# A change to a kernel

A Trainium2 kernel in Tile for eight cores. Each change is traced through the code before it is run; then its result is given, and at the end why.

## The inputs

From the reference program:

~~~python
kernel_name = 'mk_audio_tower_d1_tok_audfeat1024_r4_675259'
~~~

The reference program's inputs, by name, type and shape, before any split over the cores:

~~~text
x: bfloat16 [8, 750, 256]
L0_tok_W: bfloat16 [256, 768]
L0_tok_b: bfloat16 [256]
L0_attn_Wk: bfloat16 [256, 256]
L0_attn_Wq: bfloat16 [256, 256]
L0_attn_Wv: bfloat16 [256, 256]
L0_attn_Wp: bfloat16 [256, 256]
L0_attn_bp: bfloat16 [256]
L0_ffn_w1: bfloat16 [4, 256, 1024]
L0_ffn_b1: bfloat16 [4, 1024]
L0_ffn_w2: bfloat16 [4, 1024, 256]
L0_ffn_b2: bfloat16 [4, 256]
L0_ffn_wr: bfloat16 [256, 4]
L0_ffn_br: bfloat16 [4]
~~~

## The kernel

This version passes the check below.

~~~python
import numpy as np
import ml_dtypes
import concourse.bass as bass
import concourse.tile as tile
from concourse import mybir
from concourse.libnrt import PhysicalAddress, get_dma_mask_from_physical, logical_to_physical_core_id
BF = mybir.dt.bfloat16
F32 = mybir.dt.float32
ACT = mybir.ActivationFunctionType
ALU = mybir.AluOpType
AX = mybir.AxisListType
ENG = mybir.EngineType
T = 744
TS = [128, 128, 128, 128, 128, 104]
Q0 = [0, 384]
QN = [384, 360]
EXP_SET = "natural_log_exp_and_others"
GELU_SET = "gelu_and_others"
def input_shard_spec():
    return {"x": (("core_a", "core_b", "hbm"), None, None)}
def _consts():
    ident = np.eye(128, dtype=np.float32)
    mix = np.zeros((3, 128, 128), np.float32)
    onesp = np.zeros((3, 128, 128), np.float32)
    for k in range(3):
        for a in range(4):
            for b in range(4):
                if a != b:
                    mix[k, 32 * a, 32 * b + k] = 1.0
        for b in range(4):
            onesp[k, 0:4, 32 * b + k] = 1.0
    row0 = np.zeros((128, 128), np.float32)
    row0[0, :] = 1.0
    return np.concatenate([ident, row0, *mix, *onesp], axis=1).astype(ml_dtypes.bfloat16)
def _cf():
    p = np.arange(128)
    even = ((p % 32) < 16).astype(np.float32)
    tri = np.zeros((4, 4), np.float32)
    for e in range(4):
        for j in range(e):
            tri[e, j] = 1.0
    eps = np.full((128, 1), 1e-5, np.float32)
    hm = (p[:, None] // 16 == np.arange(8)[None, :]).astype(np.float32)
    return np.concatenate(
        [even[:, None], 1 - even[:, None], np.tile(tri.reshape(1, 16), (128, 1)), eps, hm], axis=1
    ).astype(np.float32)
def kernel(tc, ins, outs):
    nc = tc.nc
    out = outs[0]
    x = ins["x"]
    V, S, G, PE = nc.vector, nc.scalar, nc.gpsimd, nc.tensor
    cdram = nc.inline_tensor(_consts(), name="kconst_bf")
    cfdram = nc.inline_tensor(_cf(), name="kconst_f")
    with (
        tc.sbuf_pool(name="per", bufs=1) as per,
        tc.sbuf_pool(name="work", bufs=2) as work,
        tc.sbuf_pool(name="pp", bufs=3) as pp,
        tc.psum_pool(name="psS", bufs=2) as psS,
        tc.psum_pool(name="psO", bufs=1) as psO,
        tc.psum_pool(name="psM", bufs=1) as psM,
        tc.psum_pool(name="psF", bufs=2) as psF,
    ):
        cb = per.tile([128, 8, 128], BF, name="cb")
        cf = per.tile([128, 27], F32, name="cf")
        xs = per.tile([128, 6, 256], BF, name="xs")
        tw = per.tile([128, 2, 768], BF, name="tw")
        aw = per.tile([128, 4, 2, 256], BF, name="aw")
        w1 = [per.tile([128, 2, 1024], BF, name=f"w1_{e}") for e in range(4)]
        w2 = [per.tile([128, 8, 256], BF, name=f"w2_{e}") for e in range(4)]
        b1r = per.tile([32, 128], BF, name="b1r")
        b2r = per.tile([4, 256], BF, name="b2r")
        wr = per.tile([128, 2, 4], BF, name="wr")
        bb = per.tile([128, 2, 256], BF, name="bb")
        brb = per.tile([128, 4], BF, name="brb")
        xT = [per.tile([128, 2, 512], BF, name="xTa"), per.tile([128, 2, 384], BF, name="xTb")]
        twT = per.tile([128, 6, 256], BF, name="twT")
        awT = [per.tile([128, 2, 256], BF, name=f"awT{i}") for i in range(4)]
        h = [per.tile([128, 256], F32, name=f"h{i}") for i in range(6)]
        h2 = [per.tile([128, 256], F32, name=f"hr{i}") for i in range(6)]
        lgs = [per.tile([128, 3, 4], F32, name=f"lgs{i}") for i in range(2)]
        sels = [per.tile([128, 3, 4], F32, name=f"sels{i}") for i in range(2)]
        anchor = [per.tile([128, 1], F32, name=f"anc{i}") for i in range(2)]
        hn = [per.tile([128, 3, 256], BF, name=f"hn{i}") for i in range(2)]
        hnT = [per.tile([128, 2, 384], BF, name=f"hnT{i}") for i in range(2)]
        qT = [per.tile([128, 2, 384], BF, name=f"qT{i}") for i in range(2)]
        kT = [per.tile([128, 2, 2, 384], BF, name=f"kT{i}") for i in range(2)]
        v1 = [per.tile([128, 3, 16, 17], BF, name=f"v1_{i}") for i in range(2)]
        b1c = per.tile([128, 32], F32, name="b1c")
        gpad = per.tile([128, 32], BF, name="gpad")
        cg = per.tile([128, 256], BF, name="cg")
        dmat = per.tile([128, 3, 256], BF, name="dmat")
        y = [per.tile([128, 3, 256], BF, name=f"y{i}") for i in range(2)]
        yT = [per.tile([128, 2, 384], BF, name=f"yT{i}") for i in range(2)]
        xnT = [per.tile([128, 2, 384], BF, name=f"xnT{i}") for i in range(2)]
        gt = [per.tile([128, 3, 4], F32, name=f"gt{i}") for i in range(2)]
        gp = [per.tile([128, 4, 32], BF, name=f"gp{i}") for i in range(2)]
        ot = [per.tile([128, 3, 256], BF, name=f"ot{i}") for i in range(2)]
        hT = [[per.tile([128, 8, 384], BF, name=f"hT{e}")] for e in range(4)]
        rcs = [per.tile([128, 2, 3, 8, 1], F32, name=f"rc{i}") for i in range(2)]
        flag = [per.tile([1, 1], mybir.dt.int32, name=f"flag{i}") for i in range(2)]
        every = per.tile([128, 8, 6, 256], BF, name="every")
        warm = per.tile([128, 512], BF, name="warm")
        V.memset(warm[:], 0.0)
        nc.sync.dma_start(xs[:, 0:2, :], x[0, 0:256, :].rearrange("(t p) d -> p t d", p=128))
        nc.scalar.dma_start(cb[:, 0:2, :], cdram[:, 0:256].rearrange("p (k c) -> p k c", c=128))
        nc.sync.dma_start(xs[:, 2:4, :], x[0, 256:512, :].rearrange("(t p) d -> p t d", p=128))
        nc.scalar.dma_start(tw[:], ins["L0_tok_W"][:, :].rearrange("(c p) d -> p c d", p=128))
        for i, n in ((0, "Wq"), (1, "Wk"), (2, "Wv"), (3, "Wp")):
            nc.sync.dma_start(aw[:, i, :, :], ins["L0_attn_" + n][:, :].rearrange("(c p) d -> p c d", p=128))
        V.memset(bb[:], 0.0)
        G.dma_start(cf[:], cfdram[:, :])
        nc.sync.dma_start(bb[0:1, 0, :], ins["L0_tok_b"][:].unsqueeze(0))
        nc.sync.dma_start(xs[:, 4, :], x[0, 512:640, :])
        nc.sync.dma_start(xs[0:110, 5, :], x[0, 640:750, :])
        nc.sync.dma_start(bb[0:1, 1, :], ins["L0_attn_bp"][:].unsqueeze(0))
        nc.sync.dma_start(b1r[:], ins["L0_ffn_b1"][:, :].rearrange("e (m p) -> (e m) p", p=128))
        nc.sync.dma_start(wr[:], ins["L0_ffn_wr"][:, :].rearrange("(c p) e -> p c e", p=128))
        nc.sync.dma_start(brb[:], ins["L0_ffn_br"][:].unsqueeze(0).broadcast_to([128, 4]))
        for e in range(4):
            nc.sync.dma_start(w1[e][:], ins["L0_ffn_w1"][e, :, :].rearrange("(c p) h -> p c h", p=128))
        nc.sync.dma_start(b2r[:], ins["L0_ffn_b2"][:, :])
        nc.sync.dma_start(cb[:, 2:8, :], cdram[:, 256:1024].rearrange("p (k c) -> p k c", c=128))
        for e in range(4):
            nc.sync.dma_start(w2[e][:], ins["L0_ffn_w2"][e, :, :].rearrange("(m p) d -> p m d", p=128))
        ident = cb[:, 0, :]
        row0 = cb[:, 1, :]
        onesc = per.tile([128, 1], BF, name="onesc")
        V.memset(onesc[:], 1.0)
        V.memset(v1[0][:, :, :, 16:17], 1.0)
        V.memset(v1[1][:, :, :, 16:17], 1.0)
        G.memset(cg[:], 0.0)
        G.memset(gp[0][:], 0.0)
        G.memset(gp[1][:], 0.0)
        G.memset(ot[1][:, 2, :], 0.0)
        V.memset(rcs[0][:], 1.0)
        V.memset(rcs[1][:], 1.0)
        man = tc.manual_schedule(engines={ENG.Activation})
        man.__enter__()
        S.preload_act_table_set(EXP_SET)
        def big(dt=F32, n=512):
            return psS.tile([128, 2, n], dt, name="S", tag="S")
        def misc(shape, dt=F32):
            return psM.tile(shape, dt, name="m", tag="m")
        def fbank(shape, dt=F32):
            return psF.tile(shape, dt, name="f", tag="f")
        def xpose_x(g):
            tl = range(0, 4) if g == 0 else range(4, 6)
            p = big(BF, 1024) if g == 0 else misc([128, 2, 256], BF)
            for c in range(2):
                for k, i in enumerate(tl):
                    n = 128 if i < 5 else 110
                    PE.transpose(p[:, c, k * 128:k * 128 + n], xs[0:n, i, c * 128:(c + 1) * 128], ident[0:n, 0:n])
            w = 512 if g == 0 else 238
            if g == 0:
                V.tensor_copy(xT[0][:, 0, :], p[:, 0, 0:w])
                S.copy(xT[0][:, 1, :], p[:, 1, 0:w])
            else:
                V.tensor_copy(xT[1][:, :, 0:128], xT[0][:, :, 384:512])
                V.tensor_copy(xT[1][:, :, 128:128 + w], p[:, :, 0:w])
        def xpose_tw():
            p = big(BF, 1024)
            for o in range(2):
                for k in range(6):
                    PE.transpose(p[:, o, k * 128:(k + 1) * 128], tw[:, o, k * 128:(k + 1) * 128], ident)
            V.tensor_copy(twT[:, :, 0:128], p[:, 0, 0:768].rearrange("p (k o) -> p k o", k=6))
            S.copy(twT[:, :, 128:256], p[:, 1, 0:768].rearrange("p (k o) -> p k o", k=6))
        def xpose_aw(w0, e0, e1):
            p = big(BF, 1024)
            for m in range(2):
                for o in range(2):
                    for c in range(2):
                        PE.transpose(p[:, m, (c * 2 + o) * 128:(c * 2 + o + 1) * 128], aw[:, w0 + m, o, c * 128:(c + 1) * 128], ident)
            for m, e in ((0, e0), (1, e1)):
                dst, src = awT[w0 + m][:].rearrange("p c q -> p (c q)"), p[:, m, 0:512]
                if e == "v":
                    V.tensor_copy(dst, src)
                else:
                    S.copy(dst, src)
        def conv(hf, w):
            st = work.tile([128, 3, 6], F32, name="st")
            mv = work.tile([128, 3, 2], F32, name="mv")
            rs = work.tile([128, 3], F32, name="rs")
            if hf == 1:
                V.memset(mv[:], 1.0)
            for k in range(3):
                n = TS[3 * hf + k]
                hk = h[3 * hf + k]
                p = fbank([128, 256])
                pk = p[0:n, :]
                PE.matmul(pk, row0[:, 0:n], bb[:, 0, :], start=True, stop=False)
                for j in range(3):
                    for c in range(2):
                        t0 = k * 128 + 3 * j
                        PE.matmul(pk, xT[hf][:, c, t0:t0 + n], twT[:, j * 2 + c, :], start=False, stop=(j == 2 and c == 1))
                V.bn_stats(st[0:n, k, :], pk)
                if hf == 0:
                    S.copy(hk[0:n, :], pk)
                else:
                    V.tensor_copy(hk[0:n, :], pk)
                V.bn_aggr(mv[0:n, k, :], st[0:n, k, :])
            S.activation(rs[:], mv[:, :, 1], ACT.Ln, bias=cf[:, 18:19])
            S.activation(rs[:], rs[:], ACT.Exp, scale=-0.5)
            for k in range(3):
                n = TS[3 * hf + k]
                V.tensor_scalar(hn[hf][0:n, k, :], h[3 * hf + k][0:n, :], mv[0:n, k, 0:1], rs[0:n, k:k + 1], op0=ALU.subtract, op1=ALU.mult)
        def xpose(dst, src, hf, psum):
            for c in range(2):
                for k in range(3):
                    n = TS[3 * hf + k]
                    PE.transpose(psum[:, c, k * 128:k * 128 + n], src[0:n, k, c * 128:(c + 1) * 128], ident[0:n, 0:n])
            V.tensor_copy(dst[:, :, 0:QN[hf]], psum[:, :, 0:QN[hf]])
        def qk(hf, hg):
            n = QN[hf]
            for w in range(2):
                p = fbank([128, 384])
                for c in range(2):
                    PE.matmul(p[:, 0:n], awT[w][:, c, hg * 128:(hg + 1) * 128], hnT[hf][:, c, 0:n], start=(c == 0), stop=(c == 1))
                if w == 0:
                    if hf == 0 and hg == 0:
                        S.copy(qT[hf][:, hg, 0:n], p[:, 0:n])
                    else:
                        V.tensor_copy(qT[hf][:, hg, 0:n], p[:, 0:n])
                else:
                    V.tensor_scalar(kT[hf][:, hg, 0, 0:n], p[:, 0:n], cf[:, 0:1], None, op0=ALU.mult)
                    if True:
                        V.tensor_scalar(kT[hf][:, hg, 1, 0:n], p[:, 0:n], cf[:, 1:2], None, op0=ALU.mult)
        def vproj(hf):
            for k in range(3):
                n = TS[3 * hf + k]
                p = fbank([128, 256])
                for c in range(2):
                    PE.matmul(p[0:n, :], hnT[hf][:, c, k * 128:k * 128 + n], awT[2][:, c, :], start=(c == 0), stop=(c == 1))
                V.tensor_copy(v1[hf][0:n, k, :, 0:16], p[0:n, :].rearrange("p (h d) -> p h d", h=16))
        UNITS = [
            [[(0, 0, 384)], [(1, 128, 256), (2, 256, 128)]],
            [[(0, 0, 360)], [(1, 0, 360)], [(2, 0, 360)], [(3, 0, 360)], [(4, 128, 232), (5, 256, 104)]],
        ]
        po_t = {}
        def unit_qk(hf, hg, pr, u):
            par, s0 = pr // 2, 2 * (pr % 2)
            st = big()
            for a in range(2):
                off = 0
                for (kt, qo, n) in UNITS[hf][u]:
                    sp, kn = 32 * (s0 + a), TS[kt]
                    PE.matmul(
                        st[0:kn, a, off:off + n],
                        kT[kt // 3][sp:sp + 32, hg, par, (kt % 3) * 128:(kt % 3) * 128 + kn],
                        qT[hf][sp:sp + 32, hg, qo:qo + n],
                        start=True, stop=True, tile_position=(sp, 0), skip_group_check=True,
                    )
                    off += n
            return st
        def unit_exp(hf, u, st, P):
            off = 0
            for (kt, qo, n) in UNITS[hf][u]:
                kn = TS[kt]
                S.activation(P[0:kn, :, kt, qo:qo + n], st[0:kn, :, off:off + n], ACT.Exp, scale=0.25)
                off += n
                if kt >= 3 * hf:
                    G.affine_select(
                        P[0:kn, :, kt, qo:qo + kn], P[0:kn, :, kt, qo:qo + kn],
                        pattern=[[0, 2], [1, kn]], compare_op=ALU.is_ge, fill=0.0, base=0, channel_multiplier=-1,
                    )
        def av(hf, hg, pr, P, a):
            par, s0 = pr // 2, 2 * (pr % 2)
            if (hf, hg) not in po_t:
                po_t[hf, hg] = psO.tile([128, 3, 136], F32, name="po", tag="po")
            po = po_t[hf, hg]
            hl = 2 * (s0 + a) + par
            for qt in range(3):
                g = hf * 3 + qt
                n = TS[g]
                for kt in range(g + 1):
                    kn = TS[kt]
                    PE.matmul(
                        po[0:n, qt, hl * 17:hl * 17 + 17],
                        P[0:kn, a, kt, qt * 128:qt * 128 + n],
                        v1[kt // 3][0:kn, kt % 3, hg * 8 + hl, :],
                        start=(kt == 0), stop=(kt == g), skip_group_check=True,
                    )
        def norm(hf, hg):
            po = po_t[hf, hg]
            pv = po[:].rearrange("p t (h d) -> p t h d", d=17)
            rc = rcs[hf][:, hg]
            for (a, b, n) in ([(0, 3, 128)] if hf == 0 else [(0, 2, 128), (2, 3, 104)]):
                V.reciprocal(rc[0:n, a:b], pv[0:n, a:b, :, 16:17])
                V.tensor_tensor(
                    y[hf][0:n, a:b, hg * 128:(hg + 1) * 128].rearrange("p t (h d) -> p t h d", d=16),
                    pv[0:n, a:b, :, 0:16], rc[0:n, a:b].broadcast_to([n, b - a, 8, 16]), op=ALU.mult)
        def check(hf):
            r = rcs[hf][:].rearrange("p a b c d -> p (a b c d)")
            mm = work.tile([128, 2], F32, name="mm")
            ok = work.tile([128, 2], F32, name="ok")
            bad = work.tile([128, 1], BF, name="bad")
            V.tensor_reduce(mm[:, 0:1], r, axis=AX.X, op=ALU.max)
            V.tensor_reduce(mm[:, 1:2], r, axis=AX.X, op=ALU.min)
            V.tensor_scalar(ok[:, 0:1], mm[:, 0:1], 1e20, None, op0=ALU.is_le)
            V.tensor_scalar(ok[:, 1:2], mm[:, 1:2], 1e-30, ok[:, 0:1], op0=ALU.is_ge, op1=ALU.mult)
            V.tensor_scalar(bad[:], ok[:, 1:2], -1.0, 1.0, op0=ALU.mult, op1=ALU.add)
            pf = misc([1, 1])
            PE.matmul(pf[:], bad[:], onesc[:], start=True, stop=True)
            V.tensor_copy(flag[hf][:], pf[:])
        def safe_attention(hf):
            wk = [min(384, T - 384 * b) for b in range(hf + 1)]
            with tc.For_i(0, 8, 1) as hl:
                for hg in range(2):
                    qm = work.tile([128, 384], BF, name="qm")
                    V.tensor_scalar(qm[:, 0:QN[hf]], qT[hf][:, hg, 0:QN[hf]], cf[:, bass.ds(hl + 19, 1)], None, op0=ALU.mult)
                    for qt in range(3):
                        g = 3 * hf + qt
                        n = TS[g]
                        st = big()
                        for b in range(hf + 1):
                            w = min(wk[b], 128 * (g + 1) - 384 * b)
                            for par in range(2):
                                PE.matmul(st[0:n, b, 0:w], qm[:, qt * 128:qt * 128 + n], kT[b][:, hg, par, 0:w],
                                          start=(par == 0), stop=(par == 1))
                        nk = min(T, 128 * (g + 1))
                        sc = work.tile([128, 768], F32, name="sc")
                        for b in range(hf + 1):
                            w = min(wk[b], nk - 384 * b)
                            V.tensor_copy(sc[0:n, 384 * b:384 * b + w], st[0:n, b, 0:w])
                        G.affine_select(sc[0:n, 128 * g:128 * g + n], sc[0:n, 128 * g:128 * g + n], pattern=[[-1, n]],
                                        compare_op=ALU.is_ge, fill=-3e38, base=0, channel_multiplier=1)
                        mx = work.tile([128, 1], F32, name="mx")
                        V.tensor_reduce(mx[0:n], sc[0:n, 0:nk], axis=AX.X, op=ALU.max)
                        V.tensor_scalar(sc[0:n, 0:nk], sc[0:n, 0:nk], mx[0:n], None, op0=ALU.subtract)
                        pq = work.tile([128, 768], BF, name="pq")
                        S.activation(pq[0:n, 0:nk], sc[0:n, 0:nk], ACT.Exp, scale=0.25)
                        pt = psS.tile([128, 8, 128], BF, name="S", tag="S")
                        for kt in range(g + 1):
                            kn = TS[kt]
                            PE.transpose(pt[0:kn, kt, 0:n], pq[0:n, 128 * kt:128 * kt + kn], ident[0:n, 0:n])
                        ptb = work.tile([128, 6, 128], BF, name="ptb")
                        if g == 5:
                            V.tensor_copy(ptb[:, 0:5, 0:n], pt[:, 0:5, 0:n])
                            V.tensor_copy(ptb[0:104, 5, 0:n], pt[0:104, 5, 0:n])
                        else:
                            V.tensor_copy(ptb[:, 0:g + 1, 0:n], pt[:, 0:g + 1, 0:n])
                        po = psO.tile([128, 17], F32, name="po", tag="po")
                        for kt in range(g + 1):
                            kn = TS[kt]
                            PE.matmul(po[0:n, :], ptb[0:kn, kt, 0:n], v1[kt // 3][0:kn, kt % 3, bass.ds(hl + 8 * hg, 1), :].rearrange("p h d -> p (h d)"), start=(kt == 0), stop=(kt == g))
                        rq = work.tile([128, 1], F32, name="rq")
                        V.reciprocal(rq[0:n], po[0:n, 16:17])
                        V.tensor_scalar(y[hf][0:n, qt, bass.ds(hl * 16 + 128 * hg, 16)], po[0:n, 0:16], rq[0:n], None, op0=ALU.mult)
        def guard(hf):
            nonlocal man
            man.__exit__(None, None, None)
            rv = nc.values_load(flag[hf][:], min_val=0, max_val=128)
            with tc.If(rv != 0, preferred_fallthrough_block=False):
                safe_attention(hf)
                for c in range(2):
                    y_xpose(hf, c)
                mv, rs = proj(hf)
                xn = ln2(hf, mv, rs)
                xn_xpose(hf, xn)
            man = tc.manual_schedule(engines={ENG.Activation})
            man.__enter__()
            S.copy(anchor[hf][:], xnT[hf][:, 0, 0:1])
        def y_xpose(hf, c):
            pt = misc([128, 384], BF)
            for k in range(3):
                n = TS[3 * hf + k]
                PE.transpose(pt[:, k * 128:k * 128 + n], y[hf][0:n, k, c * 128:(c + 1) * 128], ident[0:n, 0:n])
            V.tensor_copy(yT[hf][:, c, 0:QN[hf]], pt[:, 0:QN[hf]])
        def proj(hf):
            st = work.tile([128, 3, 6], F32, name="st")
            mv = work.tile([128, 3, 2], F32, name="mv")
            rs = work.tile([128, 3], F32, name="rs")
            if hf == 1:
                V.memset(mv[:], 1.0)
            pb = psO.tile([128, 2, 256], F32, name="po", tag="po") if hf == 1 else None
            for k in range(3):
                i = 3 * hf + k
                n = TS[i]
                p = pb[0:n, k, :] if hf == 1 and k < 2 else fbank([128, 256])[0:n, :]
                PE.matmul(p, row0[:, 0:n], bb[:, 1, :], start=True, stop=False, skip_group_check=True)
                for c in range(2):
                    PE.matmul(p, yT[hf][:, c, k * 128:k * 128 + n], awT[3][:, c, :], start=False, stop=(c == 1), skip_group_check=True)
                V.tensor_tensor(h2[i][0:n, :], p, h[i][0:n, :], op=ALU.add)
                V.bn_stats(st[0:n, k, :], h2[i][0:n, :])
                V.bn_aggr(mv[0:n, k, :], st[0:n, k, :])
            return mv, rs
        def ln2(hf, mv, rs):
            S.activation(rs[:], mv[:, :, 1], ACT.Ln, bias=cf[:, 18:19])
            S.activation(rs[:], rs[:], ACT.Exp, scale=-0.5)
            xn = work.tile([128, 3, 256], BF, name="xn")
            for k in range(3):
                i = 3 * hf + k
                n = TS[i]
                V.tensor_scalar(xn[0:n, k, :], h2[i][0:n, :], mv[0:n, k, 0:1], rs[0:n, k:k + 1], op0=ALU.subtract, op1=ALU.mult)
            return xn
        def xn_xpose(hf, xn):
            pt = misc([128, 2, 384], BF)
            xpose(xnT[hf], xn, hf, pt)
        def router(hf):
            lg, sel = lgs[hf], sels[hf]
            if hf == 1:
                V.memset(lg[:], 0.0)
            pl = misc([128, 3, 4])
            for k in range(3):
                n = TS[3 * hf + k]
                for c in range(2):
                    PE.matmul(pl[0:n, k, :], xnT[hf][:, c, k * 128:k * 128 + n], wr[:, c, :], start=(c == 0), stop=(c == 1))
            for (a, b, n) in ([(0, 3, 128)] if hf == 0 else [(0, 2, 128), (2, 3, 104)]):
                V.tensor_tensor(lg[0:n, a:b, :], pl[0:n, a:b, :], brb[0:n].unsqueeze(1).broadcast_to([n, b - a, 4]), op=ALU.add)
            cmp = work.tile([128, 3, 4, 4], F32, name="cmp")
            eq = work.tile([128, 3, 4, 4], F32, name="eq")
            sm = work.tile([128, 3, 1], F32, name="sm")
            sl_ = work.tile([128, 3, 4], F32, name="sl_")
            lj = lg[:].unsqueeze(2).broadcast_to([128, 3, 4, 4])
            le = lg[:].unsqueeze(3).broadcast_to([128, 3, 4, 4])
            tri = cf[:, 2:18].rearrange("p (a b) -> p a b", a=4).unsqueeze(1).broadcast_to([128, 3, 4, 4])
            V.tensor_tensor(cmp[:], lj, le, op=ALU.is_gt)
            V.tensor_tensor(eq[:], lj, le, op=ALU.is_equal)
            V.tensor_tensor(eq[:], eq[:], tri, op=ALU.mult)
            V.tensor_tensor(cmp[:], cmp[:], eq[:], op=ALU.add)
            V.tensor_reduce(sel[:], cmp[:], axis=AX.X, op=ALU.add)
            V.tensor_scalar(sel[:], sel[:], 1.5, None, op0=ALU.is_lt)
            V.tensor_tensor(sl_[:], sel[:], lg[:], op=ALU.mult)
            V.tensor_reduce(sm[:], sl_[:], axis=AX.X, op=ALU.add)
            V.scalar_tensor_tensor(lg[:], lg[:], 2.0, sm[:].broadcast_to([128, 3, 4]), op0=ALU.mult, op1=ALU.subtract)
        def gates(hf):
            sel = sels[hf]
            th = work.tile([128, 3, 4], F32, name="th")
            S.activation(th[:], lgs[hf][:], ACT.Tanh, scale=0.5)
            V.tensor_scalar(th[:], th[:], 0.5, 0.5, op0=ALU.mult, op1=ALU.add)
            V.tensor_tensor(gt[hf][:], th[:], sel[:], op=ALU.mult)
            V.tensor_copy(gp[hf][:, :, 0:3], gt[hf][:].rearrange("p t e -> p e t"))
        def base(hf):
            p = misc([128, 128], BF)
            PE.transpose(p[:], gp[hf][:].rearrange("p a b -> p (a b)"), ident)
            gT = work.tile([128, 128], BF, name="gT")
            V.tensor_copy(gT[:], p[:])
            for k in range(3):
                n = TS[3 * hf + k]
                p2 = misc([128, 256])
                PE.matmul(p2[:], gT[:], dmat[:, k, :], start=True, stop=True)
                V.tensor_tensor(h2[3 * hf + k][0:n, :], p2[0:n, :], h2[3 * hf + k][0:n, :], op=ALU.add)
        def expert_consts():
            pc = misc([128, 256])
            for e in range(4):
                for m in range(8):
                    PE.matmul(pc[32 * e:32 * e + 1, :], gpad[:, e * 8 + m:e * 8 + m + 1], w2[e][:, m, :], start=(m == 0), stop=(m == 7), tile_position=(0, 32 * e))
            for e in range(4):
                V.tensor_copy(cg[32 * e:32 * e + 1, :], pc[32 * e:32 * e + 1, :])
            for k in range(3):
                pd = misc([128, 256])
                PE.matmul(pd[:], cb[:, 2 + k, :], cg[:], start=True, stop=False)
                PE.matmul(pd[:], cb[0:4, 5 + k, :], b2r[:], start=False, stop=True)
                V.tensor_copy(dmat[:, k, :], pd[:])
        def b1prep():
            pb = misc([128, 32], BF)
            PE.transpose(pb[:], b1r[:], ident[0:32, 0:32])
            V.tensor_copy(b1c[:], pb[:])
        def ffn1(hf, e, mp):
            qn = QN[hf]
            p = big()
            for a in range(2):
                m = 2 * mp + a
                for c in range(2):
                    PE.matmul(p[:, a, 0:qn], w1[e][:, c, m * 128:(m + 1) * 128], xnT[hf][:, c, 0:qn], start=(c == 0), stop=(c == 1))
            for a in range(2):
                m = 2 * mp + a
                S.activation(hT[e][0][:, m, 0:qn], p[:, a, 0:qn], ACT.Gelu, bias=b1c[:, e * 8 + m:e * 8 + m + 1])
        def ffn2(hf, e, k, alt=False):
            i = 3 * hf + k
            n = TS[i]
            p = fbank([128, 256])
            for m in range(8):
                PE.matmul(p[0:n, :], hT[e][0][:, m, k * 128:k * 128 + n], w2[e][:, m, :], start=(m == 0), stop=(m == 7))
            o = h2[i][0:n, :] if e < 3 else ot[hf][0:n, k, :]
            V.scalar_tensor_tensor(o, p[0:n, :], gt[hf][0:n, k, e:e + 1], h2[i][0:n, :], op0=ALU.mult, op1=ALU.add)
        pw = fbank([128, 512])
        for _ in range(9):
            PE.matmul(pw[:], warm[:, 0:128], warm[:], start=True, stop=True)
        xpose_x(0)
        xpose_tw()
        xpose_aw(0, "v", "s")
        conv(0, None)
        xpose_aw(2, "s", "s")
        xpose(hnT[0], hn[0], 0, misc([128, 2, 384], BF))
        qk(0, 0)
        fillers = []
        def fill(n=1):
            for _ in range(n):
                if fillers:
                    fillers.pop(0)()
        pend = []
        def flush(n=99):
            for _ in range(n):
                if pend:
                    pend.pop(0)()
        def attn_block(hf, hg, d, nfill):
            prs = (2 * d, 2 * d + 1)
            nkt = 3 * hf + 3
            nu = len(UNITS[hf])
            Ps = [pp.tile([128, 2, nkt, 384], BF, name="P", tag="P") for _ in prs]
            for u in range(nu):
                sts = [unit_qk(hf, hg, pr, u) for pr in prs]
                for st, P in zip(sts, Ps):
                    unit_exp(hf, u, st, P)
                flush(-(-len(pend) // (nu - u)))
                fill(nfill)
            for pr, P in zip(prs, Ps):
                for a in range(2):
                    pend.append(lambda hf=hf, hg=hg, pr=pr, P=P, a=a: av(hf, hg, pr, P, a))
            if d == 1:
                pend.append(lambda hf=hf, hg=hg: norm(hf, hg))
        fillers += [lambda: (vproj(0), qk(0, 1)), lambda: (xpose_x(1), conv(1, None)),
                    lambda: (xpose(hnT[1], hn[1], 1, misc([128, 2, 384], BF)), qk(1, 0)),
                    lambda: vproj(1), lambda: (qk(1, 1), b1prep())]
        for hg in range(2):
            for d in range(2):
                attn_block(0, hg, d, 1)
        pend += [lambda: y_xpose(0, 1), lambda: check(0)]
        fill(99)
        y_xpose(0, 0)
        st = {}
        def f_proj(hf):
            st["mv"] = proj(hf)
        def f_ln2(hf):
            st["xn"] = ln2(hf, *st["mv"])
            xn_xpose(hf, st["xn"])
        fillers += [lambda: None, lambda: None, lambda: None, lambda: f_proj(0), lambda: None, lambda: f_ln2(0)]
        attn_block(1, 0, 0, 1)
        attn_block(1, 0, 1, 1)
        fill(99)
        guard(0)
        S.preload_act_table_set(GELU_SET)
        S.activation(gpad[:], b1c[:], ACT.Gelu)
        for mp in range(4):
            ffn1(0, 0, mp)
        router(0)
        gates(0)
        for e in range(1, 3):
            for mp in range(4):
                ffn1(0, e, mp)
            if e == 1:
                expert_consts()
                base(0)
        S.preload_act_table_set(EXP_SET)
        fillers += [lambda e=e, k=k: ffn2(0, e, k) for e in range(3) for k in range(3)]
        attn_block(1, 1, 0, 1)
        y_xpose(1, 0)
        attn_block(1, 1, 1, 1)
        flush()
        y_xpose(1, 1)
        check(1)
        f_proj(1)
        S.preload_act_table_set(GELU_SET)
        for mp in range(4):
            ffn1(0, 3, mp)
        fill(99)
        S.preload_act_table_set(EXP_SET)
        f_ln2(1)
        for k in range(3):
            ffn2(0, 3, k)
        guard(1)
        S.preload_act_table_set(GELU_SET)
        for mp in range(4):
            ffn1(1, 0, mp)
        router(1)
        gates(1)
        base(1)
        for e in range(1, 4):
            for mp in range(4):
                ffn1(1, e, mp)
                if mp < 3:
                    ffn2(1, e - 1, mp)
        for k in range(3):
            ffn2(1, 3, k)
        man.__exit__(None, None, None)
        parts = [(0, 0, 3), (1, 0, 1), (1, 1, 2), (1, 2, 3)]
        def root_of(arm):
            base = arm.logical - arm.logical % 8
            return logical_to_physical_core_id(base, arm.node_id_4, trn_type="TRN2")
        with tc.collective(replica_groups=[list(range(8))], shared_outs=[every[:]], sems=len(parts)) as cc:
            for arm in tc.SwitchCoreId([ENG.Pool, ENG.SP], n=512):
                rank = arm.logical % 8
                dst = root_of(arm)
                if rank != 0:
                    pa = PhysicalAddress.from_phys(dst, node_id=arm.node_id_4)
                    mask = get_dma_mask_from_physical(arm.pa.phys, dst)
                    for i, (hf, a, b) in enumerate(parts):
                        cc.remote_dma(
                            every[:, rank, 3 * hf + a:3 * hf + b, :].rearrange("p t d -> p (t d)"),
                            ot[hf][:, a:b, :].rearrange("p t d -> p (t d)"),
                            remote_sem=cc.sems[i], pid=pa.pnc, routing_id=pa.rid, dma_engine_mask=mask)
                else:
                    cc.wait_entry_barrier(synchronizes=[every[:]])
                    total = sum(
                        get_dma_mask_from_physical(
                            logical_to_physical_core_id(arm.logical + r, arm.node_id_4, trn_type="TRN2"), dst).bit_count()
                        for r in range(1, 8))
                    for i, (hf, a, b) in enumerate(parts):
                        for t in range(a, b):
                            g = 3 * hf + t
                            n = TS[g]
                            nc.sync.dma_start(out[0, g * 128:g * 128 + n, :], ot[hf][0:n, t, :])
                        cc.wait_inc(cc.sems[i], total, acquire=[every[:, 1:8, 3 * hf + a:3 * hf + b, :]])
                        for t in range(a, b):
                            g = 3 * hf + t
                            n = TS[g]
                            nc.sync.dma_start(out[1:8, g * 128:g * 128 + n, :].rearrange("r p d -> p r d"), every[0:n, 1:8, g, :])
~~~

## The check

Each version is built for the chip and then run in the instruction-level simulator with its race detector on. The run must end, and the outputs must be finite and agree with the reference within bounds. A version can fail by a data race, a semaphore race, a deadlock, NaN or inf, wrong values, a read of memory that it has not written, or a refusal by the build. The simulator fills memory that was never written with NaN and refuses most reads of bytes that still belong to an earlier tile. Tile gives a tile its slot at its first write; tiles of one tag take their slots in the order in which the code first writes them, while other ready work may be reordered; a deadlock over slots is found when the kernel is built. The race detector takes semaphore waits and drains, with what follows from them, as order. Queue order serves between TensorE's matmuls and transposes, except in the row-tile case below; on another engine it does not order a compute instruction's write after an earlier compute instruction's read, whatever the distance. It also counts as data races, when nothing orders them, two engines on one PSUM bank and 32-partition quadrant, reads included; two matmuls from different row tiles of one tiling mode into one bank and quadrant; and two Pool instructions in which different Q7 cores both read or both write the same 16 partitions, the cores being counted from each operand's start partition. A wait on an engine's compute instruction covers its earlier compute instructions. Most reads of SBUF or PSUM bytes last written under another tensor's name are refused, padding included.

## Change 1, to the kernel above

~~~diff
--- before.py
+++ after.py
@@ -176,28 +176,31 @@
                     V.tensor_copy(dst, src)
                 else:
                     S.copy(dst, src)
-        def conv(hf, w):
-            st = work.tile([128, 3, 6], F32, name="st")
-            mv = work.tile([128, 3, 2], F32, name="mv")
+        lnw = {}
+        def conv_tile(hf, k):
+            if k == 0:
+                lnw[hf] = (work.tile([128, 3, 6], F32, name="st"), work.tile([128, 3, 2], F32, name="mv"))
+                if hf == 1:
+                    V.memset(lnw[hf][1][:], 1.0)
+            st, mv = lnw[hf]
+            n = TS[3 * hf + k]
+            hk = h[3 * hf + k]
+            p = fbank([128, 256])
+            pk = p[0:n, :]
+            PE.matmul(pk, row0[:, 0:n], bb[:, 0, :], start=True, stop=False)
+            for j in range(3):
+                for c in range(2):
+                    t0 = k * 128 + 3 * j
+                    PE.matmul(pk, xT[hf][:, c, t0:t0 + n], twT[:, j * 2 + c, :], start=False, stop=(j == 2 and c == 1))
+            V.bn_stats(st[0:n, k, :], pk)
+            if hf == 0:
+                S.copy(hk[0:n, :], pk)
+            else:
+                V.tensor_copy(hk[0:n, :], pk)
+            V.bn_aggr(mv[0:n, k, :], st[0:n, k, :])
+        def ln1(hf):
+            mv = lnw[hf][1]
             rs = work.tile([128, 3], F32, name="rs")
-            if hf == 1:
-                V.memset(mv[:], 1.0)
-            for k in range(3):
-                n = TS[3 * hf + k]
-                hk = h[3 * hf + k]
-                p = fbank([128, 256])
-                pk = p[0:n, :]
-                PE.matmul(pk, row0[:, 0:n], bb[:, 0, :], start=True, stop=False)
-                for j in range(3):
-                    for c in range(2):
-                        t0 = k * 128 + 3 * j
-                        PE.matmul(pk, xT[hf][:, c, t0:t0 + n], twT[:, j * 2 + c, :], start=False, stop=(j == 2 and c == 1))
-                V.bn_stats(st[0:n, k, :], pk)
-                if hf == 0:
-                    S.copy(hk[0:n, :], pk)
-                else:
-                    V.tensor_copy(hk[0:n, :], pk)
-                V.bn_aggr(mv[0:n, k, :], st[0:n, k, :])
             S.activation(rs[:], mv[:, :, 1], ACT.Ln, bias=cf[:, 18:19])
             S.activation(rs[:], rs[:], ACT.Exp, scale=-0.5)
             for k in range(3):
@@ -220,10 +223,14 @@
                         S.copy(qT[hf][:, hg, 0:n], p[:, 0:n])
                     else:
                         V.tensor_copy(qT[hf][:, hg, 0:n], p[:, 0:n])
+                elif hf == 0 and hg == 0:
+                    for par in range(2):
+                        V.tensor_scalar(kT[hf][:, hg, par, 0:n], p[:, 0:n], cf[:, par:par + 1], None, op0=ALU.mult)
                 else:
-                    V.tensor_scalar(kT[hf][:, hg, 0, 0:n], p[:, 0:n], cf[:, 0:1], None, op0=ALU.mult)
-                    if True:
-                        V.tensor_scalar(kT[hf][:, hg, 1, 0:n], p[:, 0:n], cf[:, 1:2], None, op0=ALU.mult)
+                    kk = work.tile([128, 384], BF, name="kk")
+                    V.tensor_copy(kk[:, 0:n], p[:, 0:n])
+                    for par in range(2):
+                        G.tensor_scalar(kT[hf][:, hg, par, 0:n], kk[:, 0:n], cf[:, par:par + 1], None, op0=ALU.mult)
         def vproj(hf):
             for k in range(3):
                 n = TS[3 * hf + k]
@@ -338,7 +345,7 @@
                             V.tensor_copy(ptb[0:104, 5, 0:n], pt[0:104, 5, 0:n])
                         else:
                             V.tensor_copy(ptb[:, 0:g + 1, 0:n], pt[:, 0:g + 1, 0:n])
-                        po = psO.tile([128, 17], F32, name="po", tag="po")
+                        po = misc([128, 17])
                         for kt in range(g + 1):
                             kn = TS[kt]
                             PE.matmul(po[0:n, :], ptb[0:kn, kt, 0:n], v1[kt // 3][0:kn, kt % 3, bass.ds(hl + 8 * hg, 1), :].rearrange("p h d -> p (h d)"), start=(kt == 0), stop=(kt == g))
@@ -479,7 +486,9 @@
         xpose_x(0)
         xpose_tw()
         xpose_aw(0, "v", "s")
-        conv(0, None)
+        for k in range(3):
+            conv_tile(0, k)
+        ln1(0)
         xpose_aw(2, "s", "s")
         xpose(hnT[0], hn[0], 0, misc([128, 2, 384], BF))
         qk(0, 0)
@@ -494,6 +503,9 @@
                 if pend:
                     pend.pop(0)()
         def attn_block(hf, hg, d, nfill):
+            for _ in attn_units(hf, hg, d, nfill):
+                pass
+        def attn_units(hf, hg, d, nfill):
             prs = (2 * d, 2 * d + 1)
             nkt = 3 * hf + 3
             nu = len(UNITS[hf])
@@ -504,14 +516,15 @@
                     unit_exp(hf, u, st, P)
                 flush(-(-len(pend) // (nu - u)))
                 fill(nfill)
+                yield u
             for pr, P in zip(prs, Ps):
                 for a in range(2):
                     pend.append(lambda hf=hf, hg=hg, pr=pr, P=P, a=a: av(hf, hg, pr, P, a))
             if d == 1:
                 pend.append(lambda hf=hf, hg=hg: norm(hf, hg))
-        fillers += [lambda: (vproj(0), qk(0, 1)), lambda: (xpose_x(1), conv(1, None)),
-                    lambda: (xpose(hnT[1], hn[1], 1, misc([128, 2, 384], BF)), qk(1, 0)),
-                    lambda: vproj(1), lambda: (qk(1, 1), b1prep())]
+        fillers += [lambda: vproj(0), lambda: (qk(0, 1), xpose_x(1)), lambda: conv_tile(1, 0), lambda: conv_tile(1, 1),
+                    lambda: conv_tile(1, 2), lambda: (ln1(1), xpose(hnT[1], hn[1], 1, misc([128, 2, 384], BF))),
+                    lambda: qk(1, 0), lambda: vproj(1)]
         for hg in range(2):
             for d in range(2):
                 attn_block(0, hg, d, 1)
@@ -524,10 +537,11 @@
         def f_ln2(hf):
             st["xn"] = ln2(hf, *st["mv"])
             xn_xpose(hf, st["xn"])
-        fillers += [lambda: None, lambda: None, lambda: None, lambda: f_proj(0), lambda: None, lambda: f_ln2(0)]
+        fillers += [lambda: qk(1, 1), lambda: b1prep(), lambda: f_proj(0), lambda: None, lambda: None, lambda: f_ln2(0)]
         attn_block(1, 0, 0, 1)
-        attn_block(1, 0, 1, 1)
-        fill(99)
+        rest = attn_units(1, 0, 1, 1)
+        for _ in range(3):
+            next(rest)
         guard(0)
         S.preload_act_table_set(GELU_SET)
         S.activation(gpad[:], b1c[:], ACT.Gelu)
@@ -542,6 +556,8 @@
                 expert_consts()
                 base(0)
         S.preload_act_table_set(EXP_SET)
+        for _ in rest:
+            pass
         fillers += [lambda e=e, k=k: ffn2(0, e, k) for e in range(3) for k in range(3)]
         attn_block(1, 1, 0, 1)
         y_xpose(1, 0)
~~~

### Trace

1. The diff, hunk by hunk.
   - `conv` is split into `conv_tile(hf, k)` and `ln1(hf)`. `lnw[hf]` carries the `st` and `mv` tiles of `work` between calls, and `psF` gives one bank per tile.
   - `qk`: for every call but (0,0), K goes to a new `kk` tile (tag `kk`, `work`, bf16, 384 columns), and Pool writes both halves of `kT`.
   - `safe_attention`: `po` moves from `psO` (tag `po`) to `misc` (tag `m`).
   - The startup call becomes three `conv_tile(0, k)` and `ln1(0)`.
   - `attn_block` becomes a driver over the generator `attn_units`, which yields after each unit.
   - The first filler list becomes eight entries, and `qk(1, 1)` and `b1prep()` leave it.
   - The second filler list becomes `qk(1, 1)`, `b1prep()`, `f_proj(0)`, None, None, `f_ln2(0)`.
   - Block (1,0,1) is run for three units, `guard(0)` follows, and `rest` is finished after the later EXP preload.

2. `conv_tile`. Does `lnw` hold tiles past their slots? Tags `st` and `mv` have two slots. Half 0 takes the first, half 1 the second, and `proj(0)` reuses the first after `ln1(0)` has read it. For hf=1 the `V.memset(lnw[hf][1][:], 1.0)` at k=0 precedes the first `bn_aggr`, so rows 104 to 127 of `mv[:, 2, :]` are written before the `Ln` activation reads all 128 rows. `ln1` reads `mv` only after the three tiles. This part holds together.

3. Pool in `qk`. Operands are `kk` (SBUF), `cf` (SBUF) and `kT` (SBUF). The Trainium skill's PSUM page says that GpSimd cannot touch PSUM; the PSUM bank is read by `V.tensor_copy(kk[:, 0:n], p[:, 0:n])`, so that rule is met. `kk[:, 0:n]` is written before the read over the same n, 384 or 360. All operands start at partition 0, so each Pool core keeps its own 16 partitions, and Tile tracks the `kT` write against the matmuls of `unit_qk`. Legal.

4. `po` in `safe_attention`. Is a slot held across `guard(0)`? `po_t[1, 0]` is first written in unit 0 of block (1,0,1), by the first pending `av`, and is still open when `guard(0)` comes. The move to `misc` avoids asking for the single `psO` slot inside the If. Tag `m` has one slot, and its earlier users (`y_xpose`, `b1prep`, `check`, `xn_xpose` among them) each finish their reads. No cycle appears here.

5. The first filler list. Four blocks of hf=0 have two units each, hence eight fills.
   - Block (0,0,0): `vproj(0)`, then `qk(0, 1)` with `xpose_x(1)`.
   - Block (0,0,1): `conv_tile(1, 0)`, `conv_tile(1, 1)`.
   - Block (0,1,0): `conv_tile(1, 2)`, then `ln1(1)` with the transpose.
   - Block (0,1,1): `qk(1, 0)`, `vproj(1)`.
   
   `qk(0, 1)` comes before block (0,1,0) reads it, and `vproj(0)` before the first `av`. The list is empty afterwards, so `fill(99)` does nothing.

6. `pend` entering block (1,0,0). The last unit of each block divides by `nu - u` = 1, so it empties what was pending on entry. After block (0,1,1) the block itself appends four `av` and `norm(0, 1)`. Then `pend += [lambda: y_xpose(0, 1), lambda: check(0)]` makes seven: av, av, av, av, norm, y_xpose, check. The direct call `y_xpose(0, 0)` writes only `yT[0][:, 0, :]`.

7. Block (1,0,0), with nu = 5. Each unit runs `flush(-(-len(pend) // (nu - u)))`, then `fill(nfill)`.
   - u=0: ceil(7/5) = 2, two `av` go; five remain. Filler: `qk(1, 1)`.
   - u=1: ceil(5/4) = 2, two `av` go; norm, y_xpose, check remain. Filler: `b1prep()`.
   - u=2: ceil(3/3) = 1, `norm(0, 1)` goes; y_xpose, check remain. Filler: `f_proj(0)`.
   - u=3: ceil(2/2) = 1, `y_xpose(0, 1)` goes. Filler: None.
   - u=4: `check(0)` goes. Filler: None.

8. What does `f_proj(0)` read at u=2? `proj(0)` loops `for c in range(2)` over `yT[hf][:, c, k * 128:k * 128 + n]`, so c=1 reads `yT[0][:, 1, 0:128]` for k=0. The only writer of that half outside the conditional block is `V.tensor_copy(yT[hf][:, c, 0:QN[hf]], ...)` in `y_xpose(0, 1)`, which is traced at u=3. Could scheduling repair it? No: dependencies follow the traced accesses, so the later write becomes a write after a read and must wait for the matmul. In the old list three None entries put `f_proj(0)` at u=3, behind the flush of `y_xpose(0, 1)`. The new list has only two entries ahead of it.

9. Can another write have filled the half? `yT` lies in `per` with one slot under its own name, no memset covers it, and the `safe_attention` path comes later, in `guard(0)`, and only if the flag is set. The bytes are therefore never written when the matmul takes them as its stationary operand. They hold NaN.

10. Remaining places. At `guard(0)` one `av` of block (1,0,0) is still pending (4 → 3 → 2 → 1), and its P tile stays live until `rest` resumes. P's fourth tile needs the `av` pair flushed in units 0 and 1, both before the guard. `f_ln2(0)` runs at unit 0 of `rest`, before the guard. `guard(0)` reads a flag that `check(0)` wrote in u=4. These close.

11. Weighing. The read of `yT[0][:, 1, :]` is certain on every schedule, because the trace order itself is wrong, and nothing else found comes ahead of it. The forecast is a failure on a read of never-written memory, which could also be reported as the NaN it carries.

Verdict before the run: it reads memory that it has not written, or goes out of bounds (chance of passing: 3 in 100).

### Result

The version read memory that it had not written, or went out of bounds.

~~~text
concourse.bass_interp.WorkerFailure: Worker process crashed during simulation: 1 (exit code 1), 2 (exit code 1), 3 (exit code 1), 4 (exit code 1), 5 (exit code 1), 6 (exit code 1), 7 (exit code 1), 8 (exit code 1)
Worker 1 raised RuntimeError: Attempt to read data for sbuf tensor yT0_174 (id: 65) accessed memory that's uninitialized
(The other workers' errors are in this exception's `raised`, and on stderr.)
~~~

## Trying a fix

Steps 7 to 9 found this. The message's `yT0_174` is `yT[0]`, and its uninitialized part is the half c=1 that `f_proj(0)` reads at u=2, one unit before `y_xpose(0, 1)`. Moving one None ahead of `f_proj(0)` restores the order and leaves every other filler in place.

~~~diff
--- before.py
+++ after.py
@@ -538,5 +538,5 @@
             st["xn"] = ln2(hf, *st["mv"])
             xn_xpose(hf, st["xn"])
-        fillers += [lambda: qk(1, 1), lambda: b1prep(), lambda: f_proj(0), lambda: None, lambda: None, lambda: f_ln2(0)]
+        fillers += [lambda: qk(1, 1), lambda: b1prep(), lambda: None, lambda: f_proj(0), lambda: None, lambda: f_ln2(0)]
         attn_block(1, 0, 0, 1)
         rest = attn_units(1, 0, 1, 1)
~~~

At u=3 the flush now traces `y_xpose(0, 1)` before the filler `f_proj(0)`, so both halves of `yT[0]` are written. The list keeps six entries, so `f_ln2(0)` still falls in unit 0 of `rest`, ahead of `guard(0)`. No tile is added. The remaining risk is a fault that the first one hid, around the guard with `po_t[1, 0]` and two P tiles open; the slots recounted there close, so passing is likely. Chance of passing: 86 in 100.

The patched version passed the check.

The run confirms that the order of trace was the fault and that no second one lay behind it in the check; the patched version was not run on a chip. The patch cures it and keeps every hunk, none of which was tested alone. It gives up only the place of `f_proj(0)` at unit 2. A `flush()` inside that filler, ahead of `f_proj(0)`, would also trace `y_xpose(0, 1)` first; it was not run. The count of open P tiles given before the run was too low: at `guard(0)` three are open, the one that the pending `av` still reads and the two of block (1,0,1), and they fill the three slots of `pp`.

## Why change 1 failed

The deciding rule is the check's ban on reads of memory that the version has not written. Tile takes dependencies in traced order, so a write traced later waits behind the read instead of feeding it. Before the change, three leading `lambda: None` entries held `f_proj(0)` back to unit 3, after that unit's flush. A chip would be harmed too, not run: the same traced order gives the projection stale SBUF bytes for half the channels.

The trace in hindsight. The forecast of the trace was right. Step 8 decided it, resting on the flush counts of steps 6 and 7, and these hold. The result settles step 9's question whether any earlier write filled the half: the read was refused. It was reported as a refused read, so step 11's alternative, a report of the NaN, did not appear. The closings in steps 3 and 4 on Pool operands and the `po` move are not contradicted by the pass of the patched version, which keeps those lines. Step 10's count also stands there: the patch leaves the flush pacing alone, so one `av` of block (1,0,0) is still pending at `guard(0)`, and the version was built and passed with it. Step 11 named no second fault, and none appeared.

To carry over. When a change reorders a filler queue that is drained beside a separately paced pending queue, count both queues unit by unit and check that each filler's inputs are written by something traced before it: a direct call, an earlier filler or an entry already flushed.
